# A change to a kernel

A Trainium2 kernel in Tile. Each change is traced through the code before it is run; then its result is given, and at the end why.

## The inputs

From the reference program:

~~~python
kernel_name = 'mk_gnn_preln_d4_gnn_r16_1abbb4'
~~~

The reference program's inputs, by name, type and shape:

~~~text
x: float32 [3125, 128]
src: int32 [100000]
dst: int32 [100000]
edge_attr_64: float32 [100000, 64]
edge_weight: float32 [100000]
L0_gnn_W: float32 [3, 128, 128]
L0_gnn_a_src: float32 [3, 128]
L0_gnn_a_dst: float32 [3, 128]
L0_gnn_b: float32 [3, 128]
L1_gnn_mW1: float32 [320, 128]
L1_gnn_mb1: float32 [128]
L1_gnn_mW2: float32 [128, 128]
L1_gnn_mb2: float32 [128]
L1_gnn_mW3: float32 [128, 128]
L1_gnn_mb3: float32 [128]
L1_gnn_uW1: float32 [256, 128]
L1_gnn_ub1: float32 [128]
L1_gnn_uW2: float32 [128, 128]
L1_gnn_ub2: float32 [128]
L1_gnn_gamma: float32 [128]
L1_gnn_beta: float32 [128]
L2_gnn_Wl0: float32 [128, 128]
L2_gnn_bl0: float32 [128]
L2_gnn_Wr0: float32 [128, 128]
L2_gnn_br0: float32 [128]
L2_gnn_att0: float32 [4, 32]
L2_gnn_bias0: float32 [128]
L2_gnn_g0: float32 [128]
L2_gnn_b0: float32 [128]
L2_gnn_Wl1: float32 [128, 128]
L2_gnn_bl1: float32 [128]
L2_gnn_Wr1: float32 [128, 128]
L2_gnn_br1: float32 [128]
L2_gnn_att1: float32 [4, 32]
L2_gnn_bias1: float32 [128]
L2_gnn_g1: float32 [128]
L2_gnn_b1: float32 [128]
L3_gnn_W1: float32 [128, 128]
L3_gnn_b1: float32 [128]
L3_gnn_g1: float32 [128]
L3_gnn_be1: float32 [128]
L3_gnn_W2: float32 [128, 128]
L3_gnn_b2: float32 [128]
L3_gnn_g2: float32 [128]
L3_gnn_be2: float32 [128]
~~~

## The kernel

This version passes the check below. Parts that the changes do not touch are left out, as marked.

~~~python
import math
from contextlib import ExitStack, contextmanager
import concourse.bass as bass
import concourse.tile as tile
from concourse import mybir
from concourse._compat import with_exitstack
F32 = mybir.dt.float32
BF16 = mybir.dt.bfloat16
I32 = mybir.dt.int32
AF = mybir.ActivationFunctionType
ALU = mybir.AluOpType
AX = mybir.AxisListType
# ... lines 13 to 15 left out
P = 128
C = 4
SL = C * P
# ... lines 19 to 23 left out
def general_path(ctx: ExitStack, tc: tile.TileContext, a: dict, out: bass.AP):
    nc = tc.nc
    N, D = a["x"].shape
    E, DE = a["edge_attr_64"].shape
    assert D == P and DE == RW - 4
    NT = -(-N // P)
    NL = N - (NT - 1) * P
    NP = NT * P
    EP = next(p for p in range(P - 1, 0, -1) if E % p == 0)
    J = E // EP
# ... lines 34 to 36 left out
    HEADS, HD = a["L2_gnn_att0"].shape
    LAYERS = a["L0_gnn_W"].shape[0]
    AW = D + HEADS
    const = ctx.enter_context(tc.tile_pool(name="const", bufs=1))
    node = ctx.enter_context(tc.tile_pool(name="node", bufs=1))
    dram = ctx.enter_context(tc.tile_pool(name="dram", bufs=1, space=DRAM))
    def bc(ap, shape):
        return ap.to_broadcast(shape)
    iota_row = const.tile([P, P], F32, name="iota_row")
    nc.gpsimd.iota(iota_row, pattern=[[1, P]], base=0, channel_multiplier=0,
                   allow_small_or_imprecise_dtypes=True)
    pidx = const.tile([P, 1], F32, name="pidx")
    nc.gpsimd.iota(pidx, pattern=[[0, 1]], base=0, channel_multiplier=1,
                   allow_small_or_imprecise_dtypes=True)
    ident = const.tile([P, P], F32, name="ident")
    nc.vector.tensor_scalar(ident, iota_row, pidx, None, ALU.is_equal)
    ident_bf = const.tile([P, P], BF16, name="ident_bf")
    nc.vector.tensor_copy(ident_bf, ident)
    ones = const.tile([P, P], F32, name="ones")
    nc.vector.memset(ones, 1.0)
    live = const.tile([P, 1], F32, name="live")
    nc.vector.tensor_scalar(live, pidx, float(NL), None, ALU.is_lt)
    def load_matrix(name, src):
        t = const.tile([src.shape[0], src.shape[1]], F32, name=name)
        nc.sync.dma_start(t, src)
        return t
    def load_column(name, src, n=P):
        t = const.tile([n, 1], F32, name=name)
        nc.sync.dma_start(t, bass.AP(tensor=src.tensor, offset=src.offset, ap=[[1, n], [1, 1]]))
        return t
    def load_row(name, src, n=P):
        t = const.tile([P, n], F32, name=name)
# ... lines 69 to 76 left out
    src_i = const.tile([P, NCH], I32, name="src_i")
    dst_l = const.tile([P, NCH], F32, name="dst_l")
    dst_bf = const.tile([P, NCH], BF16, name="dst_bf")
    wgt = const.tile([P, NCH], F32, name="wgt")
    tile_i = const.tile([1, G], I32, name="tile_i")
    rec = dram.tile([P * NCH, RW], F32, name="rec")
    with tc.tile_pool(name="sort", bufs=1) as sort, \
            tc.tile_pool(name="sort2", bufs=3) as sort2, \
            tc.tile_pool(name="sort_ps", bufs=1, space=PSUM) as sort_ps:
# ... lines 86 to 100 left out
        before = sort.tile([P, P], F32, name="before")
# ... lines 102 to 109 left out
        for t in range(NT):
            mask = sort2.tile([EP, J], F32, name="mask")
            nc.vector.tensor_scalar(mask, dtile, float(t), None, ALU.is_equal)
# ... lines 113 to 140 left out
        for t in range(NT):
            mask = sort2.tile([EP, J], F32, name="mask")
            nc.vector.tensor_scalar(mask, dtile, float(t), None, ALU.is_equal)
# ... lines 144 to 152 left out
        row = sort.tile([EP, J], I32, name="row")
        nc.vector.scalar_tensor_tensor(row, lane, float(NCH), slot_i, ALU.mult, ALU.add)
        ea = a["edge_attr_64"].rearrange("(p j) f -> p j f", p=EP)
        for j0 in range(0, J, JB):
            js = slice(j0, j0 + JB)
# ... lines 158 to 160 left out
            nc.scalar.copy(r[:, :, 4:RW], attr)
# ... lines 162 to 165 left out
            for j in range(JB):
                st = nc.gpsimd.indirect_dma_start(
                    out=rec, out_offset=bass.IndirectOffsetOnAxis(ap=row[:, j0 + j:j0 + j + 1], axis=0),
# ... lines 169 to 181 left out
    wp = ctx.enter_context(tc.tile_pool(name="wp", bufs=2))
    ps = ctx.enter_context(tc.tile_pool(name="ps", bufs=2, space=PSUM))
# ... lines 184 to 202 left out
    def normalized(Y, out_t):
# ... lines 204 to 207 left out
        nc.vector.tensor_sub(out_t, Y, bc(st[:, 0, :, None], [P, NT, D]))
        nc.vector.tensor_mul(sq, out_t, out_t)
# ... lines 210 to 213 left out
        nc.vector.tensor_mul(out_t, out_t, bc(st[:, 1, :, None], [P, NT, D]))
# ... lines 215 to 249 left out
        pt = ps.tile([P, SL], F32, name="bank")
# ... lines 251 to 256 left out
        pt = destination_rows(s)
# ... lines 258 to 262 left out
    def slot_by_node(s, weight):
        w = wp.tile([P, C, P], F32, name="w")
        for c in range(C):
            k = s * C + c
            if weight is None:
                nc.vector.tensor_scalar(w[:, c, :], iota_row, dst_l[:, k:k + 1], None, ALU.is_equal)
            else:
                nc.vector.tensor_scalar(w[:, c, :], iota_row, dst_l[:, k:k + 1], weight(c, k),
                                        ALU.is_equal, ALU.mult)
# ... lines 272 to 281 left out
    def segment_max(m, far, column):
        rows = ps.tile([P, SL], F32, name="rows")
        for c in range(C):
            nc.tensor.transpose(rows[:, c * P:(c + 1) * P], bc(column(c), [P, P]), ident)
        junk = wp.tile([P, SL], F32, name="junk")
        nc.vector.tensor_tensor_reduce(junk, far, rows, 1.0, -BIG, ALU.add, ALU.max, m)
# ... lines 288 to 370 left out
    def message_layer(H, deg):
# ... lines 372 to 396 left out
        for s in range(G):
# ... lines 398 to 401 left out
            nc.vector.tensor_scalar(at, destination_rows(s), pidx, None, ALU.is_equal)
# ... lines 403 to 405 left out
            et = ps.tile([DE, SL], F32, name="rows")
# ... lines 407 to 409 left out
            nc.scalar.copy(ets, et)
# ... lines 411 to 454 left out
    def dynamic_attention_layer(H, i):
# ... lines 456 to 465 left out
        att_h = const.tile([P, HEADS], F32, name=f"att_h{i}")
# ... lines 467 to 595 left out
F16 = mybir.dt.float16
U8 = mybir.dt.uint8
SP = mybir.EngineType.SP
NW = 16
FAR = 4096.0
SPREAD = 60.0
ER = 16
class Plan:
    def __init__(self, N, E, NT):
# ... lines 605 to 608 left out
        nw = -(-N // NW)
        self.nw = nw
        per = P // NW
        self.cw = []
        self.batches = []
        col = 0
        edges = [0, 1, 5, 13, NT]
        for b0, b1 in zip(edges, edges[1:]):
            c0, w0 = col, b0 * per
            for t in range(b0, b1):
                ws = range(t * per, min((t + 1) * per, nw))
                ks = [room(w * NW, (w + 1) * NW) for w in ws]
                if t > 0:
                    ks = [max(ks)] * len(ks)
                for w, k in zip(ws, ks):
                    self.cw.append((w, col, k))
                    col += k + k % 2
            self.batches.append((w0, min(b1 * per, nw), c0, col - c0))
        self.ccols = col
        self.ew = []
        col = 0
        for t in range(NT):
            cut = [0, 16, 48, 80, P] if t == 0 else [0, 64, P] if t < 3 else [0, P]
            for lo, hi in zip(cut, cut[1:]):
                lo, hi = t * P + lo, min(t * P + hi, nw * NW)
                k = room(lo, hi)
                self.ew.append((lo, hi, t, col, k))
                col += k
        self.ecols = col
@with_exitstack
def sorted_path(ctx: ExitStack, tc: tile.TileContext, a: dict, out: bass.AP, flag_out: bass.AP):
    nc = tc.nc
    N, D = a["x"].shape
    E, DE = a["edge_attr_64"].shape
    NT = -(-N // P)
    NL = N - (NT - 1) * P
    NP = NT * P
    EP = next(p for p in range(P - 3, 0, -1) if E % p == 0)
    J = E // EP
    HEADS, HD = a["L2_gnn_att0"].shape
    LAYERS = a["L0_gnn_W"].shape[0]
    HW = HD + 1
    AW = HEADS * HW
    plan = Plan(N, E, NT)
    NB = 2 * P
    KT = plan.ecols
    NE = len(plan.ew)
    const = ctx.enter_context(tc.tile_pool(name="f_const", bufs=1))
    dram = ctx.enter_context(tc.tile_pool(name="f_dram", bufs=1, space=DRAM))
    pools = []
    sm = ctx.enter_context(tc.tile_pool(name="f_sm", bufs=2))
    def bc(ap, shape):
        return ap.to_broadcast(shape)
    def bank(name):
        pool, bufs = pools[-1]
        return pool.tile([P, SL], F32, name=name, bufs=bufs.get(name, 2))
    @contextmanager
    def banks(name, **bufs):
        with tc.tile_pool(name=name, bufs=1, space=PSUM) as p:
            pools.append((p, bufs))
            yield
            pools.pop()
    iota_row = const.tile([P, P], F32, name="iota_row")
    nc.gpsimd.iota(iota_row, pattern=[[1, P]], base=0, channel_multiplier=0,
                   allow_small_or_imprecise_dtypes=True)
    pidx = const.tile([P, 1], F32, name="pidx")
    nc.gpsimd.iota(pidx, pattern=[[0, 1]], base=0, channel_multiplier=1,
                   allow_small_or_imprecise_dtypes=True)
    ident = const.tile([P, P], F32, name="ident")
    nc.vector.tensor_scalar(ident, iota_row, pidx, None, ALU.is_equal)
    ident_bf = const.tile([P, P], BF16, name="ident_bf")
    nc.vector.tensor_copy(ident_bf, ident)
    ones = const.tile([P, P], F32, name="ones")
    nc.vector.memset(ones, 1.0)
    ones_bf = const.tile([P, P], BF16, name="ones_bf")
    nc.vector.memset(ones_bf, 1.0)
    flags = const.tile([1, 8], F32, name="flags")
    nc.vector.memset(flags, 0.0)
    iota_key = const.tile([P, NT * NW], F16, name="iota_key")
    nc.gpsimd.iota(iota_key, pattern=[[1, NT * NW]], base=0, channel_multiplier=0,
# ... lines 689 to 694 stand in the diff
        nc.sync.dma_start(t, src)
        return t
    def load_column(name, src, n=P):
        t = weights[-1].tile([n, 1], F32, name=name)
        nc.sync.dma_start(t, bass.AP(tensor=src.tensor, offset=src.offset, ap=[[1, n], [1, 1]]))
        return t
    def load_row(name, src, n=P, parts=P):
        t = weights[-1].tile([parts, n], F32, name=name)
        nc.sync.dma_start(t, bass.AP(tensor=src.tensor, offset=src.offset, ap=[[0, parts], [1, n]]))
        return t
    def load_nodes(T):
        nc.vector.memset(T[:, NT - 1, :], 0.0)
        nc.scalar.dma_start(T[:, :NT - 1, :],
                            a["x"][:(NT - 1) * P, :].rearrange("(t p) f -> p t f", p=P))
        nc.scalar.dma_start(T[:NL, NT - 1, :], a["x"][(NT - 1) * P:, :])
    reads = []
    def at_register(row, i, span):
        (ld,), (r,) = nc.values_load_multi_w_load_instructions(
            row[0:1, i:i + 1], engines=[SP], min_val=0, max_val=E - span)
        if len(reads) >= 4:
            tc.add_manual_dep(ld.ins, reads[-4].ins.name,
                              mybir.DependencyInfo(mybir.DependencyClass.NoSync,
                                                   mybir.DependencyReason.DATA),
                              reason="registers are few")
        return r
    def transposed(Y, YT, name="D"):
        for t0 in range(0, NT, C):
            n = min(C, NT - t0)
            pt = bank(name)
            for i in range(n):
                nc.tensor.transpose(pt[:, i * P:(i + 1) * P], Y[:, t0 + i, :], ident)
            nc.vector.tensor_copy(YT[:, t0 * P:(t0 + n) * P], pt[:, :n * P])
        return YT
    def product(YT, W, use, name="D", n_max=C):
        width = W.shape[-1]
        for t0 in range(0, NT, n_max):
            n = min(n_max, NT - t0)
            pt = bank(name)[:, :n * width].rearrange("p (t f) -> p t f", f=width)
            for i in range(n):
                nc.tensor.matmul(pt[:, i, :], YT[:, (t0 + i) * P:(t0 + i + 1) * P], W,
                                 start=True, stop=True)
            use(t0, n, pt)
    def normalized(Y, out_t, sq):
        st = sm.tile([P, 2, NT], F32, name="ln_st")
        nc.vector.tensor_reduce(st[:, 0, :], Y, AX.X, ALU.add)
        nc.vector.tensor_scalar(st[:, 0, :], st[:, 0, :], 1.0 / D, None, ALU.mult)
        nc.vector.tensor_sub(out_t, Y, bc(st[:, 0, :, None], [P, NT, D]))
        nc.scalar.activation(sq, out_t, AF.Square)
        nc.vector.tensor_reduce(st[:, 1, :], sq, AX.X, ALU.add)
        nc.vector.tensor_scalar(st[:, 1, :], st[:, 1, :], 1.0 / D, EPS, ALU.mult, ALU.add)
        nc.scalar.activation(st[:, 1, :], st[:, 1, :], AF.Sqrt)
        nc.vector.reciprocal(st[:, 1, :], st[:, 1, :])
        nc.vector.tensor_mul(out_t, out_t, bc(st[:, 1, :, None], [P, NT, D]))
    def relu(Y):
        nc.vector.tensor_scalar(Y, Y, 0.0, None, ALU.max)
    ew_pool = ctx.enter_context(tc.tile_pool(name="f_ew", bufs=1))
    until_heads = ctx.enter_context(ExitStack())
    ew1_pool = until_heads.enter_context(tc.tile_pool(name="f_ew1", bufs=1, side="right"))
    base_c = ew_pool.tile([1, plan.nw], I32, name="base_c")
    base_e = ew_pool.tile([1, NE], I32, name="base_e")
    codes = dram.tile([E, 2], I32, name="codes")
    adj = dram.tile([NT, P, P // NW, NT * NW], F32, name="adj")
    kept = dram.tile([P, 3, plan.ccols], F32, name="kept")
    first_banks = ctx.enter_context(ExitStack())
    first_banks.enter_context(banks("f_ps0"))
    with tc.tile_pool(name="f_prep", bufs=1) as pp:
        dst_raw = pp.tile([EP, J], I32, name="dst_raw")
        nc.sync.dma_start(dst_raw, a["dst"].rearrange("(p j) -> p j", p=EP))
        src_raw = pp.tile([EP, J], I32, name="src_raw")
        nc.sync.dma_start(src_raw, a["src"].rearrange("(p j) -> p j", p=EP))
        ends_i = pp.tile([1, 2, EP], I32, name="ends_i")
        d = a["dst"]
        for i, at in enumerate((0, J - 1)):
            nc.scalar.dma_start(ends_i[:, i, :], bass.AP(tensor=d.tensor, offset=d.offset + at,
                                                         ap=[[0, 1], [J, EP]]))
        ends_f = pp.tile([1, 2, EP], F32, name="ends_f")
        nc.vector.tensor_copy(ends_f, ends_i)
        pt = bank("A")
        nc.tensor.matmul(pt[:, :EP], ones[0:1, :], ends_f[:, 0, :], start=True, stop=True)
        first = pp.tile([P, EP], F32, name="first")
        nc.vector.tensor_copy(first, pt[:, :EP])
        bound = pp.tile([P, 2], F32, name="bound")
        nc.gpsimd.iota(bound, pattern=[[NW * P, 2]], base=0, channel_multiplier=NW,
# ... lines 778 to 781 left out
        rows = a["dst"].rearrange("(b j) -> b j", j=J)
# ... lines 783 to 788 left out
        for i in range(2):
            found = pp.tile([P, J], I32, name=f"found{i}")
            nc.gpsimd.indirect_dma_start(
                out=found, out_offset=None, in_=rows,
# ... lines 793 to 812 left out
        for i, (lo, hi, _, _, k) in enumerate(plan.ew):
            lw, hw = lo // NW, hi // NW
            nc.gpsimd.tensor_scalar(ebase[:, i:i + 1], base[:, lw:lw + 1], float(E - k * P), None,
                                    ALU.min)
            nc.vector.tensor_scalar(over[:, plan.nw + i:plan.nw + i + 1], base[:, hw:hw + 1],
                                    base[:, lw:lw + 1], float(k * P), ALU.subtract, ALU.subtract)
        nc.vector.tensor_copy(base_e, ebase)
        nc.vector.tensor_reduce(flags[:, 0:1], over, AX.X, ALU.max)
        dst_f = pp.tile([EP, J], F32, name="dst_f")
        nc.vector.tensor_copy(dst_f, dst_raw)
        step = pp.tile([EP, J], F32, name="step")
        nc.vector.tensor_sub(step[:, :J - 1], dst_f[:, :J - 1], dst_f[:, 1:])
        back = pp.tile([EP, 1], F32, name="back")
        nc.vector.tensor_reduce(back, step[:, :J - 1], AX.X, ALU.max)
        nc.vector.tensor_scalar(back, back, 0.0, None, ALU.max)
        pt = bank("A")
        nc.tensor.matmul(pt[:1, :1], back, ones[:EP, 0:1], start=True, stop=True)
        nc.vector.tensor_copy(flags[:, 1:2], pt[:1, :1])
        nc.vector.tensor_sub(step[0:1, :EP - 1], ends_f[:, 1, :EP - 1], ends_f[:, 0, 1:])
        nc.vector.tensor_reduce(flags[:, 2:3], step[0:1, :EP - 1], AX.X, ALU.max)
        code = pp.tile([EP, J, 2], I32, name="code")
        wgt_raw = pp.tile([EP, J], F32, name="wgt_raw")
        nc.sync.dma_start(wgt_raw, a["edge_weight"].rearrange("(p j) -> p j", p=EP))
        nc.scalar.copy(code[:, :, 1].bitcast(F32), wgt_raw)
        nc.vector.scalar_tensor_tensor(code[:, :, 0], dst_f, 4096.0, src_raw, ALU.mult, ALU.add)
        nc.sync.dma_start(codes.rearrange("(p j) i -> p j i", p=EP), code)
    src_i = ew_pool.tile([P, KT], I32, name="src_i")
    one_wgt = ew1_pool.tile([P, KT, 2], F32, name="one_wgt")
    nc.vector.memset(one_wgt, 1.0)
    dst_l = ew_pool.tile([P, KT], F32, name="dst_l")
    dst_w = ew1_pool.tile([P, KT], F32, name="dst_w")
    def window_of(src, r, k):
        return src[bass.ds(r, P * k)].rearrange("(p k) -> p k", p=P)
    def load_edge_windows(pool):
        raw = pool.tile([P, KT], I32, name="raw", bufs=1)
        wraw = pool.tile([P, KT], F32, name="wraw", bufs=1)
        lo_r = pool.tile([P, KT], F32, name="lo_r", bufs=1)
        hi_r = pool.tile([P, KT], F32, name="hi_r", bufs=1)
        t_r = pool.tile([P, KT], F32, name="t_r", bufs=1)
        for i, (lo, hi, t, c0, k) in enumerate(plan.ew):
            cs = slice(c0, c0 + k)
            r = at_register(base_e, i, P * k)
            nc.sync.dma_start(src_i[:, cs], window_of(a["src"], r, k))
            nc.sync.dma_start(wraw[:, cs], window_of(a["edge_weight"], r, k))
            reads.append(nc.sync.dma_start(raw[:, cs], window_of(a["dst"], r, k)))
            nc.gpsimd.memset(lo_r[:, cs], float(lo))
            nc.gpsimd.memset(hi_r[:, cs], float(hi))
            nc.gpsimd.memset(t_r[:, cs], float(t * P))
        nc.vector.tensor_copy(one_wgt[:, :, 1], wraw)
        nc.vector.tensor_copy(dst_w, raw)
        nc.vector.tensor_tensor(lo_r, dst_w, lo_r, ALU.is_lt)
        nc.vector.tensor_tensor(hi_r, dst_w, hi_r, ALU.is_ge)
        nc.vector.tensor_add(lo_r, lo_r, hi_r)
        nc.vector.tensor_sub(dst_l, dst_w, t_r)
        nc.vector.scalar_tensor_tensor(dst_l, lo_r, FAR, dst_l, ALU.mult, ALU.add)
    def attention_layers(Z_out):
        with tc.tile_pool(name="f_cnt", bufs=1) as cp:
            count = cp.tile([P, NT, NP], U8, name="count")
            Z = cp.tile([P, NT, D], F32, name="Z")
            T = cp.tile([P, NT, D + 1], F32, name="T")
            load_nodes(Z)
            normalized(Z, Z, T[:, :, :D])
            relu(Z)
            ZT = cp.tile([P, NP], F32, name="ZT")
            transposed(Z, ZT)
            count_edges(count)
            load_nodes(Z_out)
            with tc.tile_pool(name="f_att", bufs=1) as ap:
                weights.append(ap)
                for l in range(LAYERS):
                    attention_layer(ap, l, count, Z, ZT, T)
            for t0 in range(0, NT, C):
                n = min(C, NT - t0)
                pt = bank("D")
                for i in range(n):
                    nc.tensor.transpose(pt[:, i * P:(i + 1) * P],
                                        ZT[:, (t0 + i) * P:(t0 + i + 1) * P], ident)
                nc.vector.tensor_add(Z_out[:, t0:t0 + n, :], Z_out[:, t0:t0 + n, :],
                                     pt[:, :n * P].rearrange("p (t f) -> p t f", f=D))
    n_key = NT * NW
# ... lines 893 to 899 stand in the diff
            nc.vector.memset(count[:, :, tail0:], 0)
            many = wp.tile([P, plan.nw], F32, name="many", bufs=1)
            below_255 = wp.tile([P, 1], F32, name="below_255", bufs=1)
            nc.vector.memset(below_255, -254.0)
            for w0, w1, c0, cols in plan.batches:
                code = wp.tile([P, cols, 2], I32, name="code", bufs=1)
                own = wp.tile([P, cols], F32, name="own", bufs=1)
                for w, col, k in plan.cw[w0:w1]:
                    r = at_register(base_c, w, P * k)
                    reads.append(nc.sync.dma_start(
                        code[:, col - c0:col - c0 + k, :],
                        codes[bass.ds(r, P * k), :].rearrange("(p k) i -> p k i", p=P)))
                    nc.gpsimd.memset(own[:, col - c0:col - c0 + k + k % 2], float(w))
                    if k % 2:
                        nc.gpsimd.memset(code[:, col - c0 + k:col - c0 + k + 1, :], 0)
                ti = wp.tile([P, cols], I32, name="ti", bufs=1)
                tf = wp.tile([P, cols], F32, name="tf", bufs=1)
                keep = wp.tile([P, 3, cols], F32, name="keep", bufs=2)
                key = keep[:, 0, :]
                low = wp.tile([P, cols], BF16, name="low", bufs=2)
                code_i = code[:, :, 0]
                nc.vector.tensor_scalar(ti, code_i, 16, None, ALU.logical_shift_right)
                nc.vector.tensor_tensor(own, ti, own, ALU.not_equal)
                nc.vector.tensor_scalar(ti, code_i, 127, None, ALU.bitwise_and)
                nc.vector.scalar_tensor_tensor(keep[:, 1, :], own, FAR, ti, ALU.mult, ALU.add)
                nc.vector.tensor_copy(low, keep[:, 1, :])
                nc.vector.tensor_scalar(ti, code_i, 12, NW - 1, ALU.logical_shift_right, ALU.bitwise_and)
# ... lines 927 to 932 stand in the diff
                    pt = bank("ABC"[w % 3])
                    for k0 in range(0, k, 8):
                        kn = min(8, k - k0)
# ... lines 936 to 947 stand in the diff
                    nc.scalar.activation(junk, pt[:, :n_key], AF.Relu, bias=below_255,
                                         accum_out=many[:, w:w + 1])
            worst = wp.tile([P, 1], F32, name="worst", bufs=1)
            nc.vector.tensor_reduce(worst, many, AX.X, ALU.add)
            pt = bank("D")
            nc.tensor.matmul(pt[:1, :1], worst, ones[:, 0:1], start=True, stop=True)
            nc.vector.tensor_copy(flags[:, 3:4], pt[:1, :1])
            load_edge_windows(wp)
            for t in range(NT):
                own_t = count[:, t, t * P:(t + 1) * P]
                nc.vector.tensor_add(own_t, own_t, ident)
    def attention_layer(cp, l, count, Z, ZT, T):
        Wx = cp.tile([P, D + 1], F32, name="Wx")
        nc.scalar.dma_start(Wx[:, :D], a["L0_gnn_W"][l])
        bias = load_column("l0_b", a["L0_gnn_b"][l])
        wd = cp.tile([P, 1], F32, name="wd")
        for key, col in (("L0_gnn_a_src", Wx[:, D:D + 1]), ("L0_gnn_a_dst", wd)):
            v = load_row(key, a[key][l])
            nc.vector.tensor_mul(v, v, Wx[:, :D])
            nc.vector.tensor_reduce(col, v, AX.X, ALU.add)
        wd_b = cp.tile([P, P], F32, name="wd_b")
        nc.vector.tensor_copy(wd_b, bc(wd, [P, P]))
        s_src = cp.tile([P, NT], F32, name="s_src")
        def keep(t0, n, pt):
            nc.vector.tensor_copy(T[:, t0:t0 + n, :], pt)
        product(ZT, Wx, keep, n_max=3)
        nc.vector.tensor_copy(s_src, T[:, :, D])
        ext = cp.tile([P, 2], F32, name="ext")
        nc.vector.tensor_reduce(ext[:, 0:1], s_src, AX.X, ALU.max)
        nc.vector.tensor_reduce(ext[:, 1:2], s_src, AX.X, ALU.min)
        pt = bank("D")
        nc.tensor.transpose(pt[:1, :P], ext[:, 0:1], ident)
        nc.tensor.transpose(pt[:1, P:2 * P], ext[:, 1:2], ident)
        top = cp.tile([1, 2], F32, name="top")
        nc.vector.tensor_reduce(top[:, 0:1], pt[:1, :P], AX.X, ALU.max)
        nc.vector.tensor_reduce(top[:, 1:2], pt[:1, P:2 * P], AX.X, ALU.min)
        nc.vector.tensor_scalar(flags[:, 4 + l:5 + l], top[:, 0:1], top[:, 1:2], SPREAD,
                                ALU.subtract, ALU.subtract)
        pt = bank("D")
        nc.tensor.matmul(pt[:, 0:1], ones[0:1, :], top[:, 0:1], start=True, stop=True)
        most = cp.tile([P, 2], F32, name="most")
        nc.vector.tensor_copy(most[:, 0:1], pt[:, 0:1])
        nc.vector.tensor_scalar(most[:, 1:2], pt[:, 0:1], -SLOPE, None, ALU.mult)
        u = cp.tile([P, NT], F32, name="u")
        nc.scalar.activation(u, s_src, AF.Exp, bias=most[:, 1:2], scale=SLOPE)
        nc.vector.tensor_mul(T[:, :, :D], T[:, :, :D], bc(u[:, :, None], [P, NT, D]))
        nc.vector.tensor_copy(T[:, :, D], u)
        parts = [(0, 9), (9, 17), (17, NT)]
        for t0, t1 in parts:
            n = (t1 - t0) * P
            db = cp.tile([P, 9 * P], F32, name="db", bufs=2)
            for n0 in range(0, n, SL):
                n1 = min(n, n0 + SL)
                pt = bank("D")[:, :n1 - n0]
                nc.tensor.matmul(pt, wd_b, ZT[:, t0 * P + n0:t0 * P + n1], start=True, stop=True)
                nc.scalar.copy(db[:, n0:n1], pt)
            live = min(n, N - t0 * P)
            far = cp.tile([P, 2], F32, name="far", bufs=2)
            nc.vector.tensor_reduce(far[:, 0:1], db[:, :live], AX.X, ALU.max)
            nc.vector.tensor_reduce(far[:, 1:2], db[:, :live], AX.X, ALU.min)
            guard = cp.tile([P, 2], F32, name="guard", bufs=2)
            nc.vector.tensor_scalar(guard[:, 0:1], far[:, 0:1], most[:, 0:1], 0.0, ALU.add, ALU.max)
            nc.vector.tensor_scalar(guard[:, 1:2], guard[:, 0:1], SLOPE - 1.0, None, ALU.mult)
            spread = cp.tile([1, 2], F32, name="spread", bufs=2)
            nc.vector.tensor_scalar(spread[:, 0:1], far[0:1, 0:1], far[0:1, 1:2], top[:, 0:1],
                                    ALU.subtract, ALU.add)
            nc.vector.tensor_scalar(spread[:, 1:2], spread[:, 0:1], top[:, 1:2], SPREAD,
                                    ALU.subtract, ALU.subtract)
            nc.vector.tensor_max(flags[:, 4 + l:5 + l], flags[:, 4 + l:5 + l], spread[:, 1:2])
            accs = [bank(x) for x in "ABC"[:-(-(t1 - t0) // 3)]]
            for st in range(NT):
                p = cp.tile([P, 9 * P], F32, name="p", bufs=4)
                if st % 2:
                    nc.scalar.activation(p[:, :n], db[:, :n], AF.Relu, bias=s_src[:, st:st + 1])
                else:
                    nc.vector.tensor_scalar(p[:, :n], db[:, :n], s_src[:, st:st + 1], 0.0, ALU.add, ALU.max)
                nc.scalar.activation(p[:, :n], p[:, :n], AF.Exp, bias=guard[:, 1:2], scale=1.0 - SLOPE)
                nc.vector.tensor_mul(p[:, :n], p[:, :n], count[:, st, t0 * P:t1 * P])
                for i in range(t1 - t0):
                    acc = accs[i // 3][:, (i % 3) * (D + 1):(i % 3 + 1) * (D + 1)]
# ... lines 1028 to 1060 left out
    X = const.tile([P, NT, D], F32, name="X")
# ... lines 1062 to 1100 left out
    def norm_few(Y, n, out_t, func):
# ... lines 1102 to 1114 left out
        for i in range(n):
            nc.scalar.activation(out_t[:, i, :], Y[:, i, :], func, bias=mean[:, i:i + 1],
                                 scale=inv[:, i:i + 1])
        yield
    def turned(Y, n, out_t, copy):
        pt = node_bank()
        for i in range(n):
            nc.tensor.transpose(pt[:, i * P:(i + 1) * P], Y[:, i, :], ident)
        copy(out_t, pt[:, :n * P])
    def times(YT, W, n):
        pt = node_bank()
# ... lines 1126 to 1132 left out
    def parts_few(R, R3, t0, n):
        rest = few("rest", bufs=2)
        cols = slice(t0 * D, (t0 + n) * D)
        out3 = [r[:, cols].rearrange("p (t f) -> p t f", f=D) for r in R3]
        nc.scalar.copy(out3[0], R)
        nc.vector.tensor_sub(rest[:, :n, :], R, out3[0])
        yield
        nc.scalar.copy(out3[1], rest[:, :n, :])
        nc.vector.tensor_sub(rest[:, :n, :], rest[:, :n, :], out3[1])
        yield
        nc.scalar.copy(out3[2], rest[:, :n, :])
# ... lines 1144 to 1156 left out
    def gather(tab, g, j0, c0, n):
        for c in reversed(range(n)):
            nc.gpsimd.indirect_dma_start(
                out=g[:, j0 + c, :], out_offset=None, in_=tab,
                in_offset=bass.IndirectOffsetOnAxis(ap=src_i[:, c0 + c:c0 + c + 1], axis=0))
    def node_by_slot(c0, n):
        row = wk.tile([P, SL], BF16, name="row", bufs=4)
        nc.sync.dma_start(row[:, :n * P], bass.AP(tensor=place_d.tensor,
# ... lines 1165 to 1167 left out
        nc.vector.tensor_scalar(at[:, :n * P], row[:, :n * P], pidx, None, ALU.is_equal)
        return at
    def slot_by_node(c0, n):
        w = wk.tile([P, C, P], F32, name="w", bufs=3)
        nc.vector.tensor_tensor(w[:, :n, :], bc(iota_row[:, None, :], [P, n, P]),
                                bc(dst_l[:, c0:c0 + n, None], [P, n, P]), ALU.is_equal)
        return w
    def by_feature(pt, R3, t, at, g, j0, n, more=None):
# ... lines 1176 to 1180 left out
        for c in range(n):
            nc.tensor.matmul(pt[:, c * P:(c + 1) * P], g[:, j0 + c, :], ident,
# ... lines 1183 to 1224 left out
    def for_messages(t0, n, H, R3):
# ... lines 1226 to 1230 left out
        nc.scalar.copy(T[:, :n, :], times(ht, W1a, n))
# ... lines 1232 to 1236 left out
    def for_heads(t0, n, H, i_layer, R3):
        h = heads[i_layer]
        HT = few("HT", bufs=3)
        turned(H, n, flat_of(HT, n), nc.scalar.copy)
# ... lines 1241 to 1248 left out
    def for_convolution(t0, n, H, i_layer, T3):
        HT = few("HT", bufs=3)
        turned(H, n, flat_of(HT, n), nc.scalar.copy)
# ... lines 1252 to 1263 left out
    def after_messages(t0, n, S, H, R3):
# ... lines 1265 to 1268 left out
        turned(S, n, flat_of(ST, n), nc.scalar.copy)
# ... lines 1270 to 1276 left out
        turned(G, n, flat_of(GT, n), nc.scalar.copy)
        yield
        HT = few("HT", bufs=3)
        turned(H[:, t0:t0 + n, :], n, flat_of(HT, n), nc.scalar.copy)
        yield
        pt = node_bank()
# ... lines 1283 to 1313 left out
    def after_convolution(t0, n, acc, i_layer, T3):
        h = conv[i_layer]
        YT, Y = few("HT", bufs=3), few("Y", bufs=2)
        live = min(n * P, plan.nw * NW - t0 * P)
        if live < n * P:
            nc.vector.memset(flat_of(YT, n)[:, live:], 0.0)
        nc.scalar.copy(flat_of(YT, n)[:, :live], acc[:, :live])
        pt = bank("N")
# ... lines 1322 to 1341 left out
    def message_layer(H, R3):
# ... lines 1343 to 1345 left out
        def rest_of_group(i, t, c0, n, x1, first, last):
# ... lines 1347 to 1355 left out
            nc.scalar.copy(x2[:, :n, D:W], one_wgt[:, c0:c0 + n, :])
# ... lines 1357 to 1377 left out
        for i, (lo, hi, t, w0, k) in enumerate(plan.ew):
            r = at_register(base_e, i, P * k)
            ea = a["edge_attr_64"][bass.ds(r, P * k), :].rearrange("(p k) f -> p k f", p=P)
            for c0, n in chunks_of(w0, k):
# ... lines 1382 to 1388 left out
                j0 = j % ER
# ... lines 1390 to 1394 left out
                for q in range(pairs):
                    m = min(2, n - 2 * q)
                    nc.tensor.transpose(et[:m * DE, q * P:(q + 1) * P],
                                        er[:, j0 + 2 * q:j0 + 2 * q + m, :].rearrange("p c f -> p (c f)"),
# ... lines 1399 to 1450 left out
        pt = bank("N")
# ... lines 1452 to 1464 left out
        nc.sync.dma_start(lane_d, lanes[:, 0:2, :].rearrange("w i p -> w (i p)"))
        pt = bank("N")
        for i in range(2):
            nc.tensor.transpose(pt[:, i * NE:(i + 1) * NE], lanes[:, 2 + i, :], ident[:NE, :NE])
        nc.vector.tensor_copy(joins, pt[:, :2 * NE].rearrange("p (i w) -> p i w", w=NE))
        breaks["lane_d"] = lane_d
    def flat(ap):
        return ap.rearrange("p h k -> p (h k)")
    def run_maxima(i, k, S):
        fwd, bwd = runs_of(breaks["fwd"], i), runs_of(breaks["bwd"], i)
        lane = wk.tile([HEADS, 2 * P], F32, name="lane")
        ld = breaks["lane_d"]
        nc.sync.dma_start(lane, bass.AP(tensor=ld.tensor, offset=ld.offset + i * 2 * P,
                                        ap=[[0, HEADS], [1, 2 * P]]))
        F = wk.tile([P, HEADS, k + 2], F32, name="F")
        B = wk.tile([P, HEADS, k + 2], F32, name="B")
        def scan():
            nc.vector.tensor_tensor_scan(flat(F), fwd, flat(S), -BIG, ALU.add, ALU.max)
            nc.vector.tensor_tensor_scan(flat(B)[:, ::-1], bwd[:, ::-1], flat(S)[:, ::-1], -BIG,
                                         ALU.add, ALU.max)
        nc.vector.memset(S[:, :, 0:k + 2:k + 1], -BIG)
        scan()
        yield
        edge = bank("E")
        nc.tensor.matmul(edge[:HEADS, 0:P], F[:, :, k], ident, start=True, stop=True)
        nc.tensor.matmul(edge[:HEADS, P:2 * P], B[:, :, 1], ident, start=True, stop=True)
        run = wk.tile([HEADS, 2, P + 1], F32, name="run")
        nc.vector.memset(run[:, 0, 0:1], -BIG)
        nc.vector.memset(run[:, 1, P:], -BIG)
        nc.vector.tensor_tensor_scan(run[:, 0, 1:], lane[:, :P], edge[:HEADS, :P], -BIG, ALU.add, ALU.max)
        nc.vector.tensor_tensor_scan(run[:, 1, P - 1::-1], lane[:, :P - 1:-1],
                                     edge[:HEADS, 2 * P - 1:P - 1:-1], -BIG, ALU.add, ALU.max)
        yield
        pt = bank("E")
        nc.tensor.matmul(pt[:, 0:HEADS], run[:, 0, 0:P], ident[:HEADS, :HEADS], start=True, stop=True)
        nc.tensor.matmul(pt[:, HEADS:2 * HEADS], run[:, 1, 1:], ident[:HEADS, :HEADS],
                         start=True, stop=True)
        nc.vector.tensor_scalar(S[:, :, 0], pt[:, 0:HEADS], breaks["joins"][:, 0, i:i + 1], None, ALU.add)
        nc.vector.tensor_scalar(S[:, :, k + 1], pt[:, HEADS:2 * HEADS], breaks["joins"][:, 1, i:i + 1],
                                None, ALU.add)
        scan()
        nc.vector.tensor_max(F, F, B)
        nc.vector.tensor_sub(S[:, :, 1:k + 1], S[:, :, 1:k + 1], F[:, :, 1:k + 1])
    def adjacency(pool):
        for t in range(NT):
            ws = [c for c in plan.cw if c[0] // per == t]
            c0, cols = ws[0][1], ws[-1][1] + ws[-1][2] + ws[-1][2] % 2 - ws[0][1]
            pk = pool.tile([P, 3, cols], F32, name="pk", padded_shape=[P, 3, most_cols])
            nc.sync.dma_start(pk, kept[:, :, c0:c0 + cols])
            low = pool.tile([P, cols], BF16, name="low", padded_shape=[P, most_cols])
            w1 = pool.tile([P, cols], BF16, name="w1", padded_shape=[P, most_cols])
            w2 = pool.tile([P, cols], BF16, name="w2", padded_shape=[P, most_cols])
            w3 = pool.tile([P, cols], BF16, name="w3", padded_shape=[P, most_cols])
            yield
            nc.scalar.copy(low, pk[:, 1, :])
            nc.scalar.copy(w1, pk[:, 2, :])
            nc.vector.tensor_sub(pk[:, 2, :], pk[:, 2, :], w1)
            nc.scalar.copy(w2, pk[:, 2, :])
            nc.vector.tensor_sub(pk[:, 2, :], pk[:, 2, :], w2)
            nc.scalar.copy(w3, pk[:, 2, :])
            yield
            for w, col, k in ws:
                sums = bank("W")
                for k0 in range(0, k, C):
                    kn = min(C, k - k0)
                    j0 = col - c0 + k0
                    by_src = pool.tile([P, P, C], BF16, name="by_src")
                    even(by_src, iota_by, low, j0, kn, ALU.is_equal)
                    by_wgt = [pool.tile([P, P, C], BF16, name=f"by_wgt{q}") for q in range(3)]
                    for q, part in enumerate((w1, w2, w3)):
                        even(by_wgt[q], by_src, part, j0, kn, ALU.mult)
                    yield
                    by_key = pool.tile([P, C, n_key], BF16, name="by_key")
                    for i in reversed(range(kn)):
                        nc.vector.tensor_scalar(by_key[:, i, :], iota_key, pk[:, 0, j0 + i:j0 + i + 1],
                                                None, ALU.is_equal)
                    for i in range(kn):
                        for q in range(3):
                            nc.tensor.matmul(sums[:, :n_key], by_wgt[q][:, :, i], by_key[:, i, :],
                                             start=(k0 + i + q == 0),
# ... lines 1545 to 1556 stand in the diff
        def scored(i, S, gs):
            _, _, t, w0, k = plan.ew[i]
            for c0, n in chunks_of(w0, k):
                j0 = c0 - w0
                g = gp.tile([P, C, D], F32, name="g2", bufs=G2)
                gs.append(g)
                gather(tab, g, 0, c0, n)
                at = node_by_slot(c0, n)
                y1 = bank("A")
                by_feature(y1, R3, t, at, g, 0, n)
                low_y = wk.tile([P, SL], F32, name="low_y", bufs=3)
                nc.scalar.mul(low_y[:, :n * P], y1[:, :n * P], SLOPE)
                nc.vector.tensor_max(low_y[:, :n * P], y1[:, :n * P], low_y[:, :n * P])
                flush()
                def score(S=S, low_y=low_y, j0=j0, n=n):
                    sp = bank("sp")
                    for c in range(n):
                        nc.tensor.matmul(sp[:, c * HEADS:(c + 1) * HEADS], low_y[:, c * P:(c + 1) * P],
                                         att_h, start=True, stop=True)
                    nc.scalar.copy(S[:, :, 1 + j0:1 + j0 + n].rearrange("p h c -> p c h"),
                                   sp[:, :n * HEADS].rearrange("p (c h) -> p c h", h=HEADS))
                late.append(score)
                yield
        def flush():
            while late:
                late.pop()()
        def weighed(i, S, exs):
            k = plan.ew[i][4]
            yield from run_maxima(i, k, S)
            ex = wk.tile([P, k, HEADS], F32, name="ex", bufs=3)
            exs.append(ex)
            nc.scalar.activation(ex.rearrange("p k h -> p h k"), S[:, :, 1:k + 1], AF.Exp)
            yield
        def summed(i, exs, gs):
            _, _, t, w0, k = plan.ew[i]
            ex = exs[0]
            if i == first_of[t]:
                accs[t] = bank("C")
            acc = accs[t]
            for c0, n in chunks_of(w0, k):
                j0 = c0 - w0
                msg = wk.tile([P, C * HEADS, HW], F32, name="msg", bufs=3)
                e = ex[:, j0:j0 + n, :].rearrange("p c h -> p (c h)")
                w = slot_by_node(c0, n)
                nc.vector.tensor_mul(msg[:, :n * HEADS, :HD],
                                     gs[j0 // C][:, :n, :].rearrange("p c (h d) -> p (c h) d", d=HD),
                                     bc(e[:, :, None], [P, n * HEADS, HD]))
                nc.scalar.copy(msg[:, :n * HEADS, HD], e)
                for c in range(n):
                    nc.tensor.matmul(acc[:, :AW], w[:, c, :],
                                     msg[:, c * HEADS:(c + 1) * HEADS, :].rearrange("p h d -> p (h d)"),
                                     start=(i == first_of[t] and j0 + c == 0),
                                     stop=(i == last_of[t] and j0 + c == k - 1))
                if j0 + n == k and i == last_of[t]:
                    acc4 = acc[:, :AW].rearrange("p (h d) -> p h d", d=HW)
                    rd = wk.tile([P, HEADS, 1], F32, name="rd4")
                    nc.vector.tensor_scalar(rd, acc4[:, :, HD:], 1e-16, None, ALU.add)
                    nc.vector.reciprocal(rd, rd)
                    if t in start_of.values():
                        accs["Y"] = collected()
                    Y = accs["Y"]
                    nc.vector.tensor_mul(Y[:, t - start_of[t], :].rearrange("p (h d) -> p h d", d=HD),
                                         acc4[:, :, :HD], bc(rd, [P, HEADS, HD]))
                    if t in batch_of:
                        queue.append(after_heads(*batch_of[t], Y, i_layer, R3, T3))
                yield
        accs = {}
        steps = lambda i: -(-plan.ew[i][4] // C) if i < NE else 0
        opened = []
        weigh = []
        def in_turn(gens):
            for g in gens:
                yield from g
        for i in range(NE + 2):
            ahead, n_ahead = iter(()), 3
            S, gs, exs = None, [], []
            if i < NE:
                S = wk.tile([P, HEADS, plan.ew[i][4] + 2], F32, name="S", bufs=3)
                ahead, n_ahead = scored(i, S, gs), steps(i)
            newest = opened[-1:] if 0 < i <= NE else []
            older = opened[:len(opened) - len(newest)]
            apart = steps(i - 1) + steps(i) + steps(i + 1) < G2 if i else False
# ... lines 1639 to 1662 left out
    def convolution_layer(i_layer, T, T3):
        for t in range(NT):
            nw = min(per, plan.nw - t * per)
            A = gp.tile([P, per, NT, NW], F32, name="A", bufs=4)
# ... lines 1667 to 1671 left out
            for st in range(NT):
                nc.tensor.matmul(acc[:, i * P:i * P + nw * NW].rearrange("p (w d) -> p w d", d=NW),
# ... lines 1674 to 1679 left out
    with tc.tile_pool(name="f_mid", bufs=1) as mid:
        R3 = [mid.tile([P, NT * D], BF16, name=f"R3{i}") for i in range(3)]
        with tc.tile_pool(name="f_big1", bufs=1) as big, tc.tile_pool(name="f_g1", bufs=2) as gp, \
                tc.tile_pool(name="f_wk1", bufs=2) as wk:
# ... lines 1684 to 1701 left out
        with tc.tile_pool(name="f_g2", bufs=2) as gp, tc.tile_pool(name="f_wk2", bufs=2) as wk, \
                banks("f_ps2", A=2, E=1, C=1, N=1, W=1):
            with tc.tile_pool(name="f_adj", bufs=2) as pool:
# ... lines 1705 to 1718 left out
    with tc.tile_pool(name="f_g3", bufs=1) as gp, banks("f_ps3", C=4, N=4):
# ... lines 1720 to 1722 left out
    bad = const.tile([1, 1], F32, name="bad")
    nc.vector.tensor_reduce(bad, flags, AX.X, ALU.max)
    nc.vector.tensor_scalar(bad, bad, 0.0, None, ALU.is_gt)
    bad_i = const.tile([1, 1], I32, name="bad_i")
# ... lines 1727 to 1729 left out
def kernel_body(ctx: ExitStack, tc: tile.TileContext, a: dict, out: bass.AP):
# ... lines 1731 to 1734 left out
    with tc.tile_pool(name="flag", bufs=1) as fp:
# ... lines 1736 to 1740 left out
def kernel(**inputs):
# ... lines 1742 to 1747 left out
    for name, v in inputs.items():
        v = _np.ascontiguousarray(v)
        arrays[f"in_{name}_dram"] = v
        args[name] = nc.dram_tensor(f"in_{name}_dram", v.shape, mybir.dt.from_np(v.dtype),
                                    kind="ExternalInput").ap()
    shape = tuple(inputs["x"].shape)
    out = nc.dram_tensor("out_0_dram", shape, F32, kind="ExternalOutput").ap()
# ... lines 1755 to 1758 left out
~~~

## The check

Each version is built for the chip and then run in the instruction-level simulator with its race detector on. The run must end, and the outputs must be finite and agree with the reference within bounds. A version can fail by a data race, a semaphore race, a deadlock, NaN or inf, wrong values, a read of memory that it has not written, or a refusal by the build. The simulator fills memory that was never written with NaN and refuses most reads of bytes that still belong to an earlier tile. Tile gives a tile its slot at its first write; tiles of one tag take their slots in the order in which the code first writes them, while other ready work may be reordered; a deadlock over slots is found when the kernel is built. The race detector takes semaphore waits and drains, with what follows from them, as order. Queue order serves between TensorE's matmuls and transposes, except in the row-tile case below; on another engine it does not order a compute instruction's write after an earlier compute instruction's read, whatever the distance. It also counts as data races, when nothing orders them, two engines on one PSUM bank and 32-partition quadrant, reads included; two matmuls from different row tiles of one tiling mode into one bank and quadrant; and two Pool instructions in which different Q7 cores both read or both write the same 16 partitions, the cores being counted from each operand's start partition. A wait on an engine's compute instruction covers its earlier compute instructions. Most reads of SBUF or PSUM bytes last written under another tensor's name are refused, padding included.

## Change 1, to the kernel above

~~~diff
--- before.py
+++ after.py
@@ -689,6 +689,8 @@
                    allow_small_or_imprecise_dtypes=True)
     iota_by = const.tile([P, P, 8], BF16, name="iota_by")
     nc.vector.tensor_copy(iota_by, bc(iota_row[:, :, None], [P, P, 8]))
+    iota_kby = const.tile([P, NT * NW, C], F16, name="iota_kby")
+    nc.vector.tensor_copy(iota_kby, bc(iota_key[:, :, None], [P, NT * NW, C]))
     weights = []
     def load_matrix(name, src):
         t = weights[-1].tile([src.shape[0], src.shape[1]], F32, name=name)
@@ -893,7 +895,8 @@
     per = P // NW
     def even(out_t, a_t, row, j0, n, op):
         n += n % 2
-        nc.vector.tensor_tensor(out_t[:, :, :n], a_t[:, :, :n], bc(row[:, None, j0:j0 + n], [P, P, n]), op)
+        nc.vector.tensor_tensor(out_t[:, :, :n], a_t[:, :, :n],
+                                bc(row[:, None, j0:j0 + n], [P, a_t.shape[1], n]), op)
     def count_edges(count):
         with tc.tile_pool(name="f_cw", bufs=2) as wp:
             tail0 = plan.nw * NW
@@ -927,6 +930,8 @@
                 nc.vector.tensor_copy(tf, ti)
                 nc.vector.tensor_scalar(ti, code_i, 7, 31, ALU.logical_shift_right, ALU.bitwise_and)
                 nc.vector.scalar_tensor_tensor(key, ti, float(NW), tf, ALU.mult, ALU.add)
+                key16 = wp.tile([P, cols], F16, name="key16", bufs=2)
+                nc.scalar.copy(key16, key)
                 nc.scalar.copy(keep[:, 2, :], code[:, :, 1].bitcast(F32))
                 nc.sync.dma_start(kept[:, :, c0:c0 + cols], keep)
                 for w, col, k in plan.cw[w0:w1]:
@@ -936,12 +941,12 @@
                         j0 = col - c0 + k0
                         by_src = wp.tile([P, P, 8], BF16, name="by_src", bufs=3)
                         even(by_src, iota_by, low, j0, kn, ALU.is_equal)
-                        for i in range(kn):
-                            by_key = wp.tile([P, n_key], BF16, name="by_key", bufs=6)
-                            nc.vector.tensor_scalar(by_key, iota_key, key[:, j0 + i:j0 + i + 1], None,
-                                                    ALU.is_equal)
-                            nc.tensor.matmul(pt[:, :n_key], by_src[:, :, i], by_key,
-                                             start=(k0 + i == 0), stop=(k0 + i == k - 1))
+                        for i0 in range(0, kn, C):
+                            by_key = wp.tile([P, n_key, C], BF16, name="by_key", bufs=3)
+                            even(by_key, iota_kby, key16, j0 + i0, min(C, kn - i0), ALU.is_equal)
+                            for i in range(i0, min(i0 + C, kn)):
+                                nc.tensor.matmul(pt[:, :n_key], by_src[:, :, i], by_key[:, :, i - i0],
+                                                 start=(k0 + i == 0), stop=(k0 + i == k - 1))
                     nc.scalar.copy(count[:, :, w * NW:(w + 1) * NW],
                                    pt[:, :n_key].rearrange("p (t d) -> p t d", d=NW))
                     junk = wp.tile([P, n_key], BF16, name="junk")
@@ -1545,12 +1550,12 @@
                                              stop=(k0 + i == k - 1 and q == 2))
                     if k0 + kn < k:
                         yield
-                rows = pool.tile([P, n_key], F32, name="rows")
+                rows = pool.tile([P, n_key], F32, name="rows", bufs=1)
                 nc.scalar.copy(rows, sums[:, :n_key])
                 nc.sync.dma_start(adj[t, :, w % per, :], rows)
                 yield
     most_cols = max(sum(c[2] + c[2] % 2 for c in plan.cw if c[0] // per == t) for t in range(NT))
-    G2 = 20
+    G2 = 19
     def dynamic_attention_layer(i_layer, R3, T3, beside):
         tab, att_h = tab2[i_layer], heads[i_layer]["att"]
         late = []
~~~

### Trace

1. Hunks in order.
 - Hunk 1 adds `iota_kby`, `[P, NT * NW, C]` F16 in the const pool, copied from `iota_key`.
 - Hunk 2 lets `even` broadcast over `a_t.shape[1]` instead of the fixed `P`.
 - Hunk 3 adds `key16` (F16, tag of that name, two slots), filled by ScalarE from `key`.
 - Hunk 4 replaces one `by_key` per edge column (six slots) with one of `[P, n_key, C]` per four columns (three slots). The matmul's moving operand becomes `by_key[:, :, i - i0]`.
 - Hunk 5 gives `rows` one slot in `adjacency`, and sets `G2` from 20 to 19.

2. Hunk 1: is `iota_key` written before it is copied? `nc.gpsimd.iota(iota_key, pattern=[[1, NT * NW]], ...` precedes the new line, and Tile orders VectorE behind Pool. The source `bc(iota_key[:, :, None], [P, NT * NW, C])` has the output's shape, as the `iota_by` copy above it does. Every one of the `NT * NW * 4` elements is written once, in a pool that stays open to the end. Nothing in it remains NaN.

3. Hunk 2: do the old callers change? `iota_by` is `[P, P, 8]`, so `shape[1]` is 128, and the `by_src` tiles passed as `a_t` in `adjacency` are `[P, P, C]`, again 128. The tile's shape is readable, since `product` uses `W.shape[-1]` on `Wx`. For the new call `shape[1]` is `NT * NW`, and `n_key = NT * NW`, so output, first input and broadcast input agree as `[P, n_key, n]`. The names `even` and `n_key` are both bound before the call runs.

4. Hunk 3: are the key values exact in F16? `code` is `dst * 4096 + src`. The source tile is `(code >> 7) & 31`, at most 31; the low destination part is `(code >> 12) & 15`. So `key` is at most 31 * 16 + 15 = 511. F16 holds integers exactly to 2048, and `iota_key` was F16 already. ScalarE's copy converts from its FP32 computation, so equality tests the same integers as the former F32 scalar did. Edges outside the window still carry a `FAR` term in `keep[:, 1, :]`, hence in `low`, so `by_src` masks them as before.

5. Is all of `key16` written, the column after an odd `k` included? `col += k + k % 2` reserves that column. For it `nc.gpsimd.memset(code[:, col - c0 + k:col - c0 + k + 1, :], 0)` writes the code. `key` is then computed over the whole width `cols`, and `nc.scalar.copy(key16, key)` covers the whole width. ScalarE reads `key` after VectorE's `scalar_tensor_tensor`, a dependency Tile tracks through `keep`. The later `kept` DMA only reads `keep`.

6. Hunk 4 by hand. With `k` = 13, `k0` = 0 and `kn` = 8: `i0` = 0 writes columns 0..3 from `key16[:, j0:j0+4]`, and matmuls use `by_src` 0..3 with `by_key` 0..3. `i0` = 4 takes the next tile, `key16[:, j0+4:j0+8]`, and `by_src` 4..7 with `by_key` 0..3. Then `k0` = 8 and `kn` = 5: `i0` = 0 is full. `i0` = 4 has `min(4, 1)` = 1, which `even` raises to 2, reading columns 12 and 13 of the window; 13 is the padding column of step 5. Only `by_key[:, :, 0]` is read. With `k` = 1 the call writes two and the matmul reads one.

7. Could a matmul read an unwritten part of a partly written `by_key`? The index `i - i0` runs below `min(C, kn - i0)`, and `even` writes at least that many columns for every one of the `n_key` rows. The strided view touches no other bytes. `start=(k0 + i == 0)` still fires on the first column only and `stop` at `k - 1`, so the accumulation group in `pt` contains the same products in the same order. One group occupies the bank, and its `first_mm` is unchanged.

8. Operand legality. VectorE takes two F16 SBUF tensors and writes BF16; both start on partition 0, so the two-input quadrant hazard does not arise. The broadcast input has a middle step of zero, as `by_src` already uses. TensorE's moving operand is BF16 in SBUF, with an element step of 4 along the partition and `n_key` columns. The bank is `[P, SL]`, 512 columns, and `pt[:, :n_key]` must fit it in the old loop too: `parts` ends at `(17, NT)` with at most nine tiles, so `NT` is at most 26 and `n_key` at most 416. That is within the 512-column limit stated by the PSUM page of the Trainium skill. Start addresses are multiples of 2 bytes.

9. Can three `by_key` slots deadlock? Each tile is written by VectorE and freed by at most four matmuls, whose other operand `by_src` was written earlier. Group m+3 waits for the matmuls of group m, which need only `by_src` and a bank already ordered ahead. No cycle appears. The slot reuse is a wait of VectorE on TensorE, generated by Tile.

10. Hunk 5, `rows` with one slot: ScalarE's copy for window w+1 waits for the `adj` DMA of window w, which needs nothing but `rows`. `sums` is simply held a little longer, with no cycle. Could the reduced `G2` starve the gather? `g2` tiles live from `scored(i)` to `summed(i)`. The interleaving test is `apart = steps(i - 1) + steps(i) + steps(i + 1) < G2`, which follows the constant: a sum of exactly 19 now takes the non-apart route. The lines that act on `apart` are left out, and the edge counts are unknown, so whether two windows ever exceed 19 steps is not shown. The printed guard leaves margin on the apart route.

11. Space. In the phase of `g2`, `iota_kby` costs at most 416 * 8 = 3328 bytes; one fewer `g2` slot returns 4 * 128 * 4 = 2048 and one fewer `rows` slot 416 * 4 = 1664, together 3712. That phase shrinks by 384 bytes. In `f_cw`, `by_key` goes from 6 * 832 = 4992 to 3 * 3328 = 9984, plus 3328 for the constant and 4 bytes per column for `key16`. The phases `f_att` and `f_big1` also carry the constant. Their totals depend on left-out `room` and pools, and cannot be formed.

12. Weighing. Shapes, values, padding columns, slots and the accumulation group all close. Open remain the SBUF total of the counting phase and the tighter `g2` ring, neither shown to fail. The riskiest new access is the rounded-up read of `key16` past an odd `k`; the zero memset of `code` and the full-width `nc.scalar.copy(key16, key)` close it. The forecast is a pass, with refusal for space as the main remaining risk.

Verdict before the run: it passes the check (chance of passing: 83 in 100).

### Result

The version passed the check. It also gave the right result on a Trainium2 chip.

## Why change 1 passed

A near version read memory that it had not written, or went out of bounds:

~~~text
RuntimeError: Attempt to read data for sbuf tensor keep_608 (id: 59) accessed memory that's uninitialized
~~~

From that version to this one:

~~~diff
--- before.py
+++ after.py
@@ -927,10 +927,10 @@
                 nc.vector.scalar_tensor_tensor(keep[:, 1, :], own, FAR, ti, ALU.mult, ALU.add)
                 nc.vector.tensor_copy(low, keep[:, 1, :])
-                key16 = wp.tile([P, cols], F16, name="key16", bufs=2)
-                nc.scalar.copy(key16, key)
                 nc.vector.tensor_scalar(ti, code_i, 12, NW - 1, ALU.logical_shift_right, ALU.bitwise_and)
                 nc.vector.tensor_copy(tf, ti)
                 nc.vector.tensor_scalar(ti, code_i, 7, 31, ALU.logical_shift_right, ALU.bitwise_and)
                 nc.vector.scalar_tensor_tensor(key, ti, float(NW), tf, ALU.mult, ALU.add)
+                key16 = wp.tile([P, cols], F16, name="key16", bufs=2)
+                nc.scalar.copy(key16, key)
                 nc.scalar.copy(keep[:, 2, :], code[:, :, 1].bitcast(F32))
                 nc.sync.dma_start(kept[:, :, c0:c0 + cols], keep)
~~~

The change could most easily have broken at the place where `key16` is filled. `key` is no tile of its own but `keep[:, 0, :]`, and the only line that writes it is `nc.vector.scalar_tensor_tensor(key, ti, float(NW), tf, ALU.mult, ALU.add)`. In the passing version `nc.scalar.copy(key16, key)` stands after that line, so Tile traces a read after a write and makes ScalarE wait for VectorE.

The near version put the copy directly after `nc.vector.tensor_copy(low, keep[:, 1, :])`. By then only `keep[:, 1, :]` had been written. Its message names `keep_608` and "uninitialized", which fits a read of row 0, and the diff moves nothing else. The rule comes from code and message: Tile tracks dependencies on writes already traced, so a read placed before its producer gets no wait for it, only the unwritten bytes.

The rest holds from the code. `key` is at most 31 * 16 + 15 = 511, exact in F16. The extra column that `even` reads after an odd `k` lies inside `cols`, because `col += k + k % 2` reserves it and a memset fills its `code`. The matmuls read only columns that `even` wrote.

The trace in hindsight. The forecast was right. Step 5 decided it: it set the copy of `key16` after VectorE's `scalar_tensor_tensor`, the very order the near version broke. Step 12 ranked the rounded-up column as the riskiest access, yet its closing line, the full-width copy, depends on the same order.

Step 11's "shrinks by 384 bytes" is 2048 + 1664 - 3328 and holds at the bound `n_key` = 416; a smaller `n_key` saves more, 2048 - 4 * `n_key`.

Steps 10 and 11 left doubts on left-out lines: the use of `apart` and the space total. The pass settles both for these inputs: the build found room and no slot deadlock with `G2 = 19` and one `rows` slot.

To carry over. When a change adds a copy of a view into a tile that several instructions fill piece by piece, find the instruction that writes exactly that piece and check that the copy stands after it in program order.
